# A change to a kernel

A Trainium2 kernel in raw Bass. Each change is traced through the code before it is run; then its result is given, and at the end why.

## The inputs

From the reference program:

~~~python
kernel_name = 'mk_vit_tower_d2_tok_img256_r4_f50cce'
~~~

The reference program's inputs, by name, type and shape:

~~~text
x: float32 [16, 3, 128, 128]
L0_tok_conv_w: float32 [64, 3, 16, 16]
L0_tok_conv_b: float32 [64]
L0_tok_ln_w: float32 [64]
L0_tok_ln_b: float32 [64]
L0_tok_qkv_w: float32 [192, 64]
L0_tok_qkv_b: float32 [192]
L0_tok_proj_w: float32 [64, 64]
L0_tok_proj_b: float32 [64]
L0_tok_ff_w1: float32 [256, 64]
L0_tok_ff_b1: float32 [256]
L0_tok_ff_w2: float32 [64, 256]
L0_tok_ff_b2: float32 [64]
L0_attn_ln_gamma: float32 [64]
L0_attn_ln_beta: float32 [64]
L0_attn_Wq: float32 [64, 64]
L0_attn_bq: float32 [64]
L0_attn_Wk: float32 [64, 64]
L0_attn_bk: float32 [64]
L0_attn_Wv: float32 [64, 64]
L0_attn_bv: float32 [64]
L0_attn_Wpos: float32 [64, 64]
L0_attn_u_bias: float32 [4, 16]
L0_attn_v_bias: float32 [4, 16]
L0_attn_Wout: float32 [64, 64]
L0_attn_bout: float32 [64]
L0_ffn_gate_w: float32 [64, 16]
L0_ffn_gate_b: float32 [16]
L0_ffn_w1: float32 [16, 64, 128]
L0_ffn_b1: float32 [16, 128]
L0_ffn_w2: float32 [16, 128, 64]
L0_ffn_b2: float32 [16, 64]
L0_ffn_gamma: float32 [64]
L0_ffn_beta: float32 [64]
L1_attn_w_qkv: float32 [192, 64]
L1_attn_w_proj: float32 [64, 64]
L1_attn_qn_w: float32 [2]
L1_attn_kn_w: float32 [2]
L1_ffn_ln1_w: float32 [64]
L1_ffn_ln2_w: float32 [64]
L1_ffn_wq: float32 [64, 64]
L1_ffn_wk: float32 [32, 64]
L1_ffn_wv: float32 [32, 64]
L1_ffn_wo: float32 [64, 64]
L1_ffn_router_w: float32 [8, 64]
L1_ffn_w1: float32 [8, 170, 64]
L1_ffn_w2: float32 [8, 64, 170]
L1_ffn_w3: float32 [8, 170, 64]
~~~

## The kernel

This version passes the check below. Parts that the changes do not touch are left out, as marked.

~~~python
from contextlib import ExitStack
import numpy as np
import concourse.bass as bass
# ... lines 4 to 9 stand in the diff
ACT = mybir.ActivationFunctionType
AX = mybir.AxisListType
B, C, IMG, PATCH = 16, 3, 128, 16
D = 64
S = (IMG // PATCH) ** 2
NB = B // 2
NT = NB * S
NQ = NT // 128
KC = C * PATCH * PATCH // 128
FF = 256
E0, F0 = 16, 128
E1, F1 = 8, 170
H1ROWS = E1 * F1
# ... lines 23 to 41 left out
def tower_program(nc, patches, first, second, third, half_consts, moe0_w1, moe0_w2, moe1_w1, moe1_w3, moe1_w2, out):
    with ExitStack() as ctx:
        def sb(name, shape, dt=F32):
            return ctx.enter_context(nc.sbuf_tensor(name, shape, dt))
        sems = {}
# ... lines 47 to 50 left out
        P = [ctx.enter_context(nc.psum_tensor(f"bank{i}", [128, 512], F32)) for i in range(8)]
        pos_scratch = nc.dram_tensor("pos_scratch", [2, NB // 2, 8, (S + 1) * S], F32, kind="Internal").ap()
        xt = sb("xt", [128, KC, 2 * NT])
# ... lines 54 to 61 left out
        for base, names in (("cols0", COL0), ("cols1", COL1), ("cols2", COL2)):
            for i, name in enumerate(names):
# ... lines 64 to 73 stand in the diff
        conv_t, xn0, h0_t, a0_t, h1_t, h2_t = (big(n) for n in ("conv_t", "xn0", "h0_t", "a0_t", "h1_t", "h2_t"))
        centred, xn = big("centred"), big("xn")
        hid = [sb(f"hid{i}", [128, NT]) for i in range(4)]
        pe_b = sb("pe_b", [128, S])
# ... lines 78 to 80 left out
        rout = sb("rout", [128, 16])
        msq = sb("msq", [128, 8])
        minus_half = sb("minus_half", [128, 16])
        q_bd = sb("q_bd", [128, NB, 128])
# ... lines 85 to 91 stand in the diff
        rowmax = [sb(f"rowmax{i}", [128, 8]) for i in range(2)]
        rowsum = [sb(f"rowsum{i}", [128, 32]) for i in range(2)]
# ... lines 94 to 97 left out
        V32 = xt[:, 0:4, :].rearrange("p k n -> p (k n)").rearrange("p (g c) -> p g c", c=32)
        out_ts = [sb(f"out_ts{i}", [128, 512]) for i in range(2)]
# ... lines 100 to 107 stand in the diff
        logit = sb("logit", [128, 8, E0])
        top8 = sb("top8", [128, 8, 8])
# ... lines 110 to 115 left out
        hot = [sb(f"hot{i}", [128, 8, E0]) for i in range(2)]
        gates = sb("gates", [128, 8, E0])
        resid = sb("resid", [128, 8, E0])
        gates3 = sb("gates3", [128, NQ, 128], BF16)
# ... lines 120 to 127 stand in the diff
            return t.rearrange("p (a b) -> p a b", a=n)
        def over(t, n):
            return t.unsqueeze(2).to_broadcast([t.shape[0], t.shape[1], n])
        def each(t, n):
            return t.unsqueeze(1).to_broadcast([t.shape[0], n, t.shape[1]])
# ... lines 133 to 143 left out
            def s(self, what):
                return sems[f"attn_{what}"]
            def wait(self, engine, what, n):
                engine.wait_ge(sems[f"attn_{what}"], self.base[what] + n)
# ... lines 148 to 151 left out
        attn0 = Attn(8, 1.0 / np.sqrt(8.0), V0, w["mask8"],
                     dict(q=2, k_psum=2, k=1, v_psum=1, v=2, keys=8, context=8, context_t=8, context_sb=2))
        attn1 = Attn(4, 1.0 / 8.0, V4, w["mask4"],
                     dict(q=4, k_psum=2, k=1, v_psum=1, v=2, keys=4, context=4, context_t=4, context_sb=1), shift=True)
        attn2 = Attn(8, 1.0 / np.sqrt(2.0), V32, w["maskr"],
                     dict(q=2, k=1, v_psum=1, v=4, context=NB, context_t=NB, context_sb=1), units=4 * NB)
        attn3 = Attn(4, 1.0 / 4.0, V4, w["mask4"],
# ... lines 159 to 165 stand in the diff
                     "pos_psum", "pos_sb", "h3_psum", "h3", "h3_nb", "y_n", "y_turned", "y", "gate_psum", "gap",
                     "egap", "gates", "gates3", "gates_turned", "gates3_turned", "gates_sb",
                     "up0", "gate_b0", "relu0", "hid0", "moe0_out", "z", "z_turned", "h4",
                     "xb_n", "xb_turned", "xb", "qk_psum", "sq", "ms", "root", "qk_n", "qk_turned",
# ... lines 170 to 182 left out
        def _(sp):
            sp.dma_start(pk["first"][:], first).then_inc(sems["first"], 16)
            for k in range(KC):
                sp.dma_start(xt[:, k, :], patches[k]).then_inc(s_x[k], 16)
# ... lines 187 to 199 stand in the diff
                    sp.dma_start(pos_scratch[h, u].rearrange("g (i t) -> i g t", t=S + 1),
                                 pos_sb[u][64 * h:64 * h + 64]).then_inc(s_pos_out[u], 16)
            for u in range(4):
                sp.wait_ge(s_pos_out[u], 32)
# ... lines 204 to 207 left out
            sp.wait_ge(sems["out_ready"], 1)
            sp.dma_start(out, out_n[:]).then_inc(sems["out"], 16)
            sp.wait_ge(sems["out"], 16)
        @block.tensor
        def _(pe):
            mm = nc.tensor.matmul
# ... lines 214 to 217 left out
            def ffn(n, src):
                banks = [P[i] for i in (2, 3, 4, 5)]
                for f in range(2):
                    for h in range(2):
                        lhs = w["up_lo" if h == 0 else "up_hi"][:, 128 * f:128 * f + 128]
                        mm(banks[2 * f + h][:], lhs, src[:], start=True, stop=True).then_inc(sems[f"ffn{n}_up"], 1)
# ... lines 224 to 242 left out
            def turn_probs(a, u):
                a.wait(pe, "probs", u + 1)
                if u >= 2:
                    a.wait(pe, "probs_t", u - 1)
                for x in range(4):
                    last = nc.tensor.transpose(P[2 + u % 2][:, 128 * x:128 * x + 128],
                                               prob[u % 2][:, 128 * x:128 * x + 128], ident)
# ... lines 250 to 256 stand in the diff
                        if u == 0:
                            a.wait(pe, "q", 2)
                        if u >= 2:
                            a.wait(pe, "centred", u - 1)
                        cols = 512 // a.per
                        for n in range(a.per):
                            if a.causal:
                                mm(P[u % 2][:, cols * n:cols * n + cols], identb, w["causal"][:, 0:cols],
                                   start=True, stop=False)
# ... lines 266 to 275 stand in the diff
                            a.wait(pe, "v", 2)
                        if u >= 2:
                            a.wait(pe, "context", u - 1)
                        for x in range(4):
                            b, hp = a.per * u + x // (4 // a.per), x % (4 // a.per)
                            for h in range(2):
                                last = mm(P[4 + u % 2][64 * h:64 * h + 64, wide * x:wide * x + wide],
# ... lines 283 to 289 stand in the diff
                for q in range(NQ):
                    last = mm(dst[:, 128 * q:128 * q + 128], src[:, 128 * q:128 * q + 128], weight,
                              start=True, stop=True)
                last.then_inc(done, 1)
            pe.wait_ge(sems["second"], 16)
            mm(P[6][:, 0:S], w["wpos"][0:64, :], w["pe_s"][0:64, :], start=True, stop=True).then_inc(sems["setup_pos"], 1)
# ... lines 296 to 301 left out
            last.then_inc(sems["conv"], 1)
# ... lines 303 to 309 left out
            attn0.wait(pe, "context_sb", 1)
            mm(P[4][:], w["wq0"], a0_t[:], start=True, stop=True).then_inc(attn0.s("k_psum"), 1)
            mm(P[5][:], w["wk0"], a0_t[:], start=True, stop=True).then_inc(attn0.s("k_psum"), 1)
            values(attn0, a0_t, w["wv0"])
            attention(attn0)
            attn0.wait(pe, "context_sb", 2)
            mm(P[0][:], w["wp0"], ctx_t[:], start=True, stop=True).then_inc(sems["h1_psum"], 1)
# ... lines 317 to 323 left out
            mm(P[4][:], w["wq1"], xa_t[:], start=True, stop=True).then_inc(attn1.s("k_psum"), 1)
            mm(P[5][:], w["wk1"], xa_t[:], start=True, stop=True).then_inc(attn1.s("k_psum"), 1)
# ... lines 326 to 328 left out
            for u in range(4):
                if u >= 2:
                    pe.wait_ge(sems["pos_sb"], u - 1)
# ... lines 332 to 335 left out
            pe.wait_ge(sems["pos_sb"], 4)
# ... lines 337 to 345 left out
            def gates_turn3(dst, wait, done):
# ... lines 347 to 350 left out
                last.then_inc(sems[done], 1)
            pe.wait_ge(sems["gates"], 1)
            for q in range(NQ):
                last = nc.tensor.transpose(P[6][0:32, 128 * q:128 * q + 128],
                                           gates[:, 2 * q:2 * q + 2, :].rearrange("p a b -> p (a b)"), ident)
# ... lines 356 to 363 stand in the diff
                for h in range(2):
                    pe.wait_ge(sems["hid0"], 2 * e + h + 1)
                    last = mm(P[4][64 * h:64 * h + 64, :], w2_sb[:, D * e:D * e + D], gated[(2 * e + h) % 4][:],
                              start=False, stop=(e == E0 - 1), skip_group_check=True)
                return last
            for e in range(E0):
                for h in range(2):
# ... lines 371 to 378 stand in the diff
                       gates_t3[:], start=True, stop=True).then_inc(sems["gate_b0"], 1)
                if e >= 1:
                    down0(e - 1)
            down0(E0 - 1).then_inc(sems["moe0_out"], 1)
# ... lines 383 to 393 left out
            pe.wait_ge(sems["qk_n"], 2)
            for o in range(2):
                for q in range(NQ):
# ... lines 397 to 403 stand in the diff
                    if g == 0:
                        pe.wait_ge(sems["ops2"], 2 * b + 2)
                    if u >= 2:
# ... lines 407 to 416 stand in the diff
                    if u == 0:
# ... lines 418 to 420 left out
                    for x in range(4):
                        last = mm(P[4 + b % 2][32 * x:32 * x + 32, 128 * g:128 * g + 128],
# ... lines 423 to 429 stand in the diff
                    if b >= 1:
                        a.wait(pe, "context", b)
                    for g in range(4):
# ... lines 433 to 439 stand in the diff
            project_n(ctx_t, w["wp2"], P[0], sems["h5_psum"])
# ... lines 441 to 443 left out
            for bank, name in ((4, "wq3"), (5, "wqs3"), (2, "wk3"), (3, "wks3")):
                mm(P[bank][:], w[name], xc_t[:], start=True, stop=True).then_inc(sems["rope_psum"], 1)
# ... lines 446 to 452 left out
            for q in range(NQ):
                last = mm(P[7][:, 16 * q:16 * q + 16], f_t[:, 128 * q:128 * q + 128], w["router"], start=True, stop=True)
# ... lines 455 to 462 stand in the diff
                    pe.wait_ge(sems["hid1"], 2 * t + h + 1)
                    last = mm(P[4][64 * h:64 * h + 64, :], d1_sb[0:rows, D * t:D * t + D],
                              gated[(2 * t + h) % 4][0:rows, :], start=(t == 0), stop=(t == T1 - 1))
                return last
            for t in range(T1):
                rows = min(128, H1ROWS - 128 * t)
                for h in range(2):
# ... lines 470 to 481 stand in the diff
                    down1(t - 1)
# ... lines 483 to 486 left out
        def _(act):
            ac = nc.scalar.activation
            def gelu(n):
                for i in range(4):
                    act.wait_ge(sems[f"ffn{n}_up"], i + 1)
                    ac(hid[i][:], P[2 + i][:], ACT.Gelu_apprx_tanh,
                       bias=col["ff_b1a" if i < 2 else "ff_b1b"]).then_inc(sems[f"ffn{n}_gelu"], 1)
            def even_values(a):
                a.wait(act, "v_psum", 1)
                ac(a.V[0:64, :, 0:a.hd], P[7][0:64, :].rearrange("p (a b) -> p a b", b=a.hd),
# ... lines 497 to 502 stand in the diff
                        if u >= 2:
                            a.wait(act, "mixed", u - 1)
# ... lines 505 to 516 stand in the diff
                attn2.wait(act, "mixed", 4 * b + 4)
                if b >= 2:
                    act.wait_ge(sems["on"], b - 1)
                ac(out_ts[b % 2][:], P[4 + b % 2][:], ACT.Copy).then_inc(sems["ots"], 1)
            act.wait_ge(sems["first"], 16)
            act.wait_ge(sems["conv"], 1)
            ac(conv_t[:], P[0][:], ACT.Identity, bias=col["conv_b"]).then_inc(sems["conv_t"], 1)
            gelu(0)
            act.wait_ge(sems["second"], 16)
            act.wait_ge(sems["zeros"], 5)
            attn0.wait(act, "k_psum", 2)
            ac(k_t[:], P[5][:], ACT.Identity, bias=col["bk0"]).then_inc(attn0.s("k"), 1)
            ac(q_bd[0:64, :, 0:64], heads(P[4][0:64, :], NB), ACT.Identity,
               bias=col["bq0"][0:64]).then_inc(attn0.s("q"), 1)
            even_values(attn0)
            attention(attn0, attn0.units)
            attn0.wait(act, "context_t", attn0.units)
            ac(ctx_t[:], P[6][:], ACT.Identity, bias=col["bv0"]).then_inc(attn0.s("context_sb"), 1)
            gelu(1)
            act.wait_ge(sems["h2_turned"], 1)
            ac(h2_n[:], P[0][:], ACT.Copy).then_inc(sems["h2_n"], 1)
            act.wait_ge(sems["xa_turned"], 1)
            ac(xa_t[:], P[1][:], ACT.Identity, bias=col["beta1"], scale=col["gamma1"]).then_inc(sems["xa"], 1)
# ... lines 540 to 546 left out
            ac(k_t[:], P[5][:], ACT.Identity, bias=col["bk1"]).then_inc(attn1.s("k"), 1)
            even_values(attn1)
            for u in range(4):
                act.wait_ge(sems["pos_psum"], u + 1)
                ac(pos_sb[u][:, :, 1:S + 1], heads(P[2 + u % 2][:], 8), ACT.Copy).then_inc(sems["pos_sb"], 1)
            attention(attn1, attn1.units)
            attn1.wait(act, "context_t", attn1.units)
            ac(ctx_t[:], P[6][:], ACT.Identity, bias=col["bv1"]).then_inc(attn1.s("context_sb"), 1)
            act.wait_ge(sems["third"], 16)
            act.wait_ge(sems["y_turned"], 1)
            ac(y_t[:], P[1][:], ACT.Copy).then_inc(sems["y"], 1)
            act.wait_ge(sems["gap"], 1)
            ac(egap[:], gap[:], ACT.Exp).then_inc(sems["egap"], 1)
            act.wait_ge(sems["gates_turned"], 1)
            ac(gates_t[:], P[6][0:32, :], ACT.Copy).then_inc(sems["gates_sb"], 1)
            UB = [P[0], P[1], P[5], P[6]]
            for i in range(2 * E0):
                act.wait_ge(sems["up0"], i + 1)
                if i >= 2:
# ... lines 566 to 572 stand in the diff
                act.wait_ge(sems["qk_psum"], n + 1)
                ac(sq[:, 512 * n:512 * n + 512], P[2 + n][:], ACT.Square).then_inc(sems["sq"], 1)
# ... lines 575 to 577 left out
            for h in range(2):
                ac(v_out[0:64, :, :, 6 * h:6 * h + 2], v_in[0:64, :, h], ACT.Copy).then_inc(attn2.s("v"), 1)
            act.wait_ge(sems["ms"], 2)
            ac(qk_r, qk_ms, ACT.Sqrt).then_inc(sems["root"], 1)
            act.wait_ge(sems["qk_turned"], 1)
            ac(q_bd[0:64, :, 0:64], heads(P[4][0:64, :], NB), ACT.Copy,
               scale=col["qn"][0:64]).then_inc(attn2.s("q"), 1)
            act.wait_ge(sems["qk_turned"], 2)
            ac(k_t[:], P[5][:], ACT.Copy, scale=col["kn"]).then_inc(attn2.s("k"), 1)
            attention(attn2, N32)
            attn2.wait(act, "context_t", NB)
            ac(ctx_t[:], P[6][:], ACT.Copy).then_inc(attn2.s("context_sb"), 1)
            act.wait_ge(sems["xc_turned"], 1)
            ac(xc_t[:], P[1][:], ACT.Copy, scale=col["ln1"]).then_inc(sems["xc"], 1)
            even_values(attn3)
            attention(attn3, attn3.units)
            attn3.wait(act, "context_t", attn3.units)
            ac(ctx_t[:], P[6][:], ACT.Copy).then_inc(attn3.s("context_sb"), 1)
            act.wait_ge(sems["f_turned"], 1)
            ac(f_t[:], P[1][:], ACT.Copy, scale=col["ln2"]).then_inc(sems["f"], 1)
            act.wait_ge(sems["shift1"], 1)
            ac(resid[:, :, 0:E1], logit[:, :, 0:E1], ACT.Exp).then_inc(sems["exp1"], 1)
            for i in range(2 * T1):
                rows = min(128, H1ROWS - 128 * (i // 2))
                act.wait_ge(sems["a1"], i + 1)
                if i >= 2:
                    act.wait_ge(sems["hid1"], i - 1)
                ac(relu_h[i % 2][0:rows, :], P[i % 2][0:rows, :], ACT.Silu).then_inc(sems["silu1"], 1)
            act.wait_ge(sems["moe1_out"], 1)
            ac(o_t[:], P[4][:], ACT.Copy).then_inc(sems["o_sb"], 1)
        @block.vector
        def _(dve):
            v = nc.vector
            steps = [0]
            def link(ins):
                steps[0] += 1
                ins.then_inc(sems["dve_step"], 1)
                dve.wait_ge(sems["dve_step"], steps[0])
            def link_all(ins):
                steps[0] += 1
                ins.then_inc(sems["dve_step"], 1)
            def moments(src):
                for g in range(8):
                    link_all(v.bn_stats(stats[:, g, :], src[:, D * g:D * g + D]))
                dve.wait_ge(sems["dve_step"], steps[0])
                for g in range(8):
                    link_all(v.bn_aggr(mv[:, g, :], stats[:, g, :]))
                dve.wait_ge(sems["dve_step"], steps[0])
            powers = [0]
            def root(n):
                powers[0] += 1
                dve.wait_ge(sems["rout"], powers[0])
# ... lines 630 to 634 left out
            def double_norm(src, dst, done, eps2):
# ... lines 636 to 640 left out
                scaled(dst, rout[:, 0:8]).then_inc(done, 1)
# ... lines 642 to 645 left out
            def centre_scores(a, u):
                a.wait(dve, "scores", u + 1)
                if u >= 2:
                    a.wait(dve, "probs", u - 1)
                src = P[u % 2][:]
# ... lines 651 to 657 stand in the diff
            def normalise(a, u):
                a.wait(dve, "mixed", u + 1)
                if u >= 2:
                    a.wait(dve, "context_t", u - 1)
                o = P[4 + u % 2][:, 0:8 * (a.hd + 1)].rearrange("p (g d) -> p g d", g=8)
                link(v.reciprocal(rowsum[u % 2][:, 0:8], o[:, :, a.hd]))
# ... lines 664 to 674 stand in the diff
                    link_all(v.tensor_tensor(hot[k][:, :, 0:n], iota, over(topf[:, :, k], n), ALU.is_equal))
                dve.wait_ge(sems["dve_step"], steps[0])
                for k in range(2):
                    link_all(v.tensor_tensor(hot[k][:, :, 0:n], hot[k][:, :, 0:n], over(w12[:, :, k], n), ALU.mult))
                dve.wait_ge(sems["dve_step"], steps[0])
                v.tensor_tensor(gates[:, :, 0:n], hot[0][:, :, 0:n], hot[1][:, :, 0:n],
                                ALU.add).then_inc(sems[done], 1)
                dve.wait_ge(sems[done], 1)
            def split3(n, done):
# ... lines 684 to 686 left out
                r = resid[:, :, 0:n].rearrange("p (q h) e -> p q h e", h=2)
                link(v.tensor_copy(part(0), g))
# ... lines 689 to 694 stand in the diff
            dve.wait_ge(sems["conv_n"], 1)
# ... lines 696 to 699 left out
            scaled(xn0[:], rout[:, 0:8]).then_inc(sems["n0"], 1)
            dve.wait_ge(sems["xn0_turned"], 1)
            dve.wait_ge(sems["pe_b"], 1)
            v.scalar_tensor_tensor(out=heads(h0_t[:], NB), in0=heads(P[2][:], NB), scalar=col["ln_w"],
                                   in1=each(pe_b[:], NB), op0=ALU.mult, op1=ALU.add).then_inc(sems["h0"], 1)
            dve.wait_ge(sems["ffn0_down"], 1)
            v.tensor_scalar(a0_t[:], P[7][:], col["ff_b2"], None, ALU.add).then_inc(attn0.s("context_sb"), 1)
            dve.wait_ge(sems["zeros"], 5)
            attn0.wait(dve, "k_psum", 1)
            v.tensor_scalar(q_bd[64:128, :, 64:128], heads(P[4][64:128, :], NB), col["bq0"][64:128], None,
                            ALU.add).then_inc(attn0.s("q"), 1)
# ... lines 711 to 734 left out
            v.tensor_scalar(rin[:, 0:8], mv[:, :, 1], EPS, None, ALU.add).then_inc(sems["rin"], 1)
# ... lines 736 to 741 stand in the diff
                                 each(w["gate_b"], 8), ALU.add))
            for g in range(8):
                link_all(v.max(top8[:, g, :], logit[:, g, :]))
            dve.wait_ge(sems["dve_step"], steps[0])
            for g in range(8):
                link_all(v.max_index(top8i[:, g, :], top8[:, g, :], logit[:, g, :]))
            v.tensor_tensor(gap[:], top8[:, :, 1], top8[:, :, 0], ALU.subtract).then_inc(sems["gap"], 1)
            dve.wait_ge(sems["dve_step"], steps[0])
# ... lines 750 to 755 left out
            dve.wait_ge(sems["zeros"], 5)
            split3(E0, "gates3")
            dve.wait_ge(sems["gates3_turned"], 1)
            v.tensor_copy(gates_t3[:], P[5][:].bitcast(BF16)[:, 0:NT]).then_inc(sems["gates_sb"], 1)
# ... lines 760 to 764 left out
            v.tensor_tensor(z_t[:], P[4][:], y_t[:], ALU.add).then_inc(sems["z"], 1)
# ... lines 766 to 772 left out
            dve.wait_ge(sems["h3_nb"], 1)
            v.tensor_tensor(h4_n[:], centred[:], h3_nb[:], ALU.add).then_inc(sems["h4"], 1)
# ... lines 775 to 779 left out
            scaled(xn[:], rout[:, 0:8]).then_inc(sems["xb_n"], 1)
            for n in range(2):
                dve.wait_ge(sems["sq"], n + 1)
# ... lines 783 to 793 left out
            for n in range(2):
                v.tensor_tensor(qk_n[:, 2 * n:2 * n + 2].rearrange("p q o (a d) -> p (q o a) d", d=2),
                                P[2 + n][:].rearrange("p (a d) -> p a d", d=2),
                                over(qk_ms[:, 256 * n:256 * n + 256], 2), ALU.mult).then_inc(sems["qk_n"], 1)
# ... lines 798 to 800 left out
            def normalise32(b):
                dve.wait_ge(sems["on"], b + 1)
# ... lines 803 to 811 left out
                dve.wait_ge(sems["dve_step"], steps[0])
                for h in range(2):
                    p = slice(64 * h, 64 * h + 64)
                    of = o[p, :, 6 * h:6 * h + 6].rearrange("p a (o d) -> p a o d", o=2)
                    last = v.tensor_tensor(cn[p], of[:, :, :, 0:2],
                                           rs[p].unsqueeze(3).to_broadcast([64, 16, 2, 2]), ALU.mult)
# ... lines 818 to 827 stand in the diff
            v.tensor_tensor(h5_n[:], P[0][:], h4_n[:], ALU.add).then_inc(sems["h5"], 1)
            dve.wait_ge(sems["h5"], 1)
            moments(h5_n)
            link(v.tensor_scalar(rin[:, 8:16], mv[:, :, 1], EPS, None, ALU.add))
# ... lines 832 to 835 left out
            scaled(xn[:], rout[:, 0:8]).then_inc(sems["xc_n"], 1)
            scaled(x_n[:], rout[:, 8:16]).then_inc(sems["x_n"], 1)
            for i, bank in enumerate((4, 5, 2, 3)):
# ... lines 839 to 841 left out
                if i == 1:
                    dve.wait_ge(sems["dve_step"], steps[0])
# ... lines 844 to 847 left out
            dve.wait_ge(sems["dve_step"], steps[0])
# ... lines 849 to 856 left out
            link(v.tensor_tensor(msq[:], mv[:, :, 0], mv[:, :, 0], ALU.mult))
            link(v.scalar_tensor_tensor(out=rin[:, 0:8], in0=mv[:, :, 1], scalar=1e-6, in1=msq[:], op0=ALU.add,
                                        op1=ALU.add))
# ... lines 860 to 865 stand in the diff
            v.tensor_tensor(logit[:, :, 0:E1], lg, over(gap[:], E1), ALU.subtract).then_inc(sems["shift1"], 1)
            dve.wait_ge(sems["exp1"], 1)
            link(v.tensor_reduce(wsum[:], resid[:, :, 0:E1], AX.X, ALU.add))
            link(v.reciprocal(gap[:], wsum[:]))
            link(v.tensor_tensor(logit[:, :, 0:E1], resid[:, :, 0:E1], over(gap[:], E1), ALU.mult))
            for g in range(8):
                link_all(v.max(top8[:, g, :], logit[:, g, 0:E1]))
            dve.wait_ge(sems["dve_step"], steps[0])
# ... lines 874 to 876 left out
            dve.wait_ge(sems["dve_step"], steps[0])
# ... lines 878 to 882 left out
            dve.wait_ge(sems["half_m"], 2)
            split3(E1, "gates31")
            dve.wait_ge(sems["gates1_turned"], 1)
            v.tensor_copy(gates_t3[:], P[7][:].bitcast(BF16)[:, 0:NT]).then_inc(sems["gates1_sb"], 1)
            for i in range(2 * T1):
                rows = min(128, H1ROWS - 128 * (i // 2))
                dve.wait_ge(sems["silu1"], i + 1)
                dve.wait_ge(sems["b1"], i + 1)
# ... lines 891 to 899 left out
        def _(pool):
            g = nc.gpsimd
            n_pow = [0]
            def power(cols):
                n_pow[0] += 1
                pool.wait_ge(sems["rin"], n_pow[0])
                g.tensor_tensor(rout[:, 0:cols], rin[:, 0:cols], minus_half[:, 0:cols],
                                ALU.pow).then_inc(sems["rout"], 1)
            def keys(a):
                cols = S * a.per
                for u in range(a.units):
# ... lines 911 to 914 left out
                    for n in range(a.per):
                        b = a.per * u + n
                        ins = g.tensor_tensor(
# ... lines 918 to 923 stand in the diff
            g.memset(qv_bd[:], 0.0).then_inc(sems["zeros"], 1)
            pool.wait_ge(sems["zeros"], 3)
            g.memset(V0[0:64, :, 8:9], 1.0).then_inc(sems["zeros"], 1)
            g.memset(V0[64:128, :, 17:18], 1.0).then_inc(sems["zeros"], 1)
            pool.wait_ge(sems["zeros"], 5)
            pool.wait_ge(sems["first"], 16)
            g.tensor_scalar(pe_b[:], w["pe_t"], col["ln_b"], None, ALU.add).then_inc(sems["pe_b"], 1)
            pool.wait_ge(sems["half_m"], 1)
# ... lines 932 to 943 stand in the diff
            power(8)
            pool.wait_ge(sems["h2_n"], 1)
            g.tensor_tensor(heads(h2_nb[:], 8), heads(h2_n[:], 8), each(w["bout"], 8), ALU.add).then_inc(sems["h2_nb"], 1)
# ... lines 947 to 965 stand in the diff
            attn2.wait(pool, "q", 2)
            for b in range(NB):
                if b >= 2:
# ... lines 969 to 982 stand in the diff
            g.memset(gates3[:], 0.0).then_inc(sems["half_m"], 1)
            power(16)
def block_diagonal(a):
    k, n = a.shape
    out = np.zeros((2 * k, 2 * n), a.dtype)
# ... lines 988 to 1004 left out
def lay_out(a):
# ... lines 1006 to 1060 left out
    third = {
        "gate": block_diagonal(a["L0_ffn_gate_w"]), "gate_b": np.tile(a["L0_ffn_gate_b"], (128, 1)),
        "iota": np.tile(np.arange(E0, dtype=f), (128, 1)), "b2": rows128(block_diagonal(a["L0_ffn_b2"])),
        "b1": a["L0_ffn_b1"].T, "gamma": np.tile(a["L0_ffn_gamma"], (128, 1)),
# ... lines 1065 to 1115 left out
~~~

## The check

Each version is built for the chip and then run in the instruction-level simulator with its race detector on. The run must end, and the outputs must be finite and agree with the reference within bounds. A version can fail by a data race, a semaphore race, a deadlock, NaN or inf, wrong values, a read of memory that it has not written, or a refusal by the build. The simulator fills memory that was never written with NaN and refuses most reads of bytes that still belong to an earlier tile.

## Change 1, to the kernel above

~~~diff
--- before.py
+++ after.py
@@ -4,6 +4,7 @@
 from concourse import mybir
 F32 = mybir.dt.float32
 BF16 = mybir.dt.bfloat16
+F32R = mybir.dt.float32r
 U16 = mybir.dt.uint16
 U32 = mybir.dt.uint32
 ALU = mybir.AluOpType
@@ -64,10 +65,12 @@
                 col[name] = w[base][:, i:i + 1]
         ident = w["ident"]
         identb = w["identb"]
-        w1_half = [sb(f"w1_half{h}", [128, E0 * F0]) for h in range(2)]
+        w1_split = [sb(f"w1_split{i}", [128, E0 * F0], F32R) for i in range(2)]
+        raw0 = xt[:, 0:2, :].rearrange("p k n -> p (k n)")
+        raw1 = xt[:, 2:5, :].rearrange("p k n -> p (k n)")[:, 0:2 * H1ROWS]
         w2_sb = sb("w2_sb", [128, E0 * D])
-        u1_half = [sb(f"u1_half{h}", [128, H1ROWS]) for h in range(2)]
-        u3_half = [sb(f"u3_half{h}", [128, H1ROWS]) for h in range(2)]
+        u_split = [sb(f"u_split{i}", [128, 2 * H1ROWS], F32R) for i in range(2)]
+        x_split = [sb(f"x_split{h}", [128, NT], F32R) for h in range(2)]
         d1_sb = sb("d1_sb", [128, T1 * D])
         def big(name):
             return sb(name, [128, NT])
@@ -85,7 +88,7 @@
         qv_bd = sb("qv_bd", [128, NB, 128])
         k_t = big("k_t")
         R = [sb(f"R{i}", [128, 512]) for i in range(2)]
-        L = [sb(f"L{i}", [128, 4, 128]) for i in range(2)]
+        L = [qv_bd[:, 4 * i:4 * i + 4, :] for i in range(2)]
         cen_s = [sb(f"cen_s{i}", [128, 512]) for i in range(2)]
         prob = [sb(f"prob{i}", [128, 512]) for i in range(2)]
         prob_t = [sb(f"prob_t{i}", [128, 512]) for i in range(2)]
@@ -100,8 +103,10 @@
         bqu = sb("bqu", [128, 1])
         bqv = sb("bqv", [128, 1])
         p_pos = sb("p_pos", [128, 4, S])
-        pos_sb = [sb(f"pos_sb{i}", [128, 8, S + 1]) for i in range(4)]
-        shifted = [sb(f"shifted{i}", [128, 8, S]) for i in range(4)]
+        pos_all = sb("pos_all", [128, 4, 8, S + 1])
+        shifted_all = sb("shifted_all", [128, 4, 8, S])
+        pos_sb = [pos_all[:, i] for i in range(4)]
+        shifted = [shifted_all[:, i] for i in range(4)]
         xa_t, h2_n, h2_nb, h3_n, y_n, y_t, z_t = (big(n) for n in ("xa_t", "h2_n", "h2_nb", "h3_n", "y_n", "y_t", "z_t"))
         h3_nb, h4_n, xb_t = (big(n) for n in ("h3_nb", "h4_n", "xb_t"))
         xc_t, x_n, x2_n, fin_n, f_t, o_t, out_n, h5_n = conv_t, xn0, h0_t, a0_t, h1_t, h2_t, h2_n, h2_nb
@@ -120,8 +125,9 @@
         gates_t3 = sb("gates_t3", [128, NT], BF16)
         gates_t = sb("gates_t", [2 * E0, NT])
         relu_h = out_ts
-        sq, qk_ms, qk_r = w1_half[0][:, 0:1024], w1_half[0][:, 1024:1536], w1_half[0][:, 1536:2048]
-        qk_n = w1_half[1][:, 0:1024].rearrange("p (q o c) -> p q o c", q=NQ, o=2)
+        sq = shifted_all[:, 0:2].rearrange("p i g t -> p (i g t)")
+        qk_ms, qk_r = (shifted[i].rearrange("p g t -> p (g t)") for i in (2, 3))
+        qk_n = pos_all[:].rearrange("p i g t -> p (i g t)")[:, 0:1024].rearrange("p (q o c) -> p q o c", q=NQ, o=2)
         rope = [xt[:, 4 + i // 2, NT * (i % 2):NT * (i % 2) + NT] for i in range(4)]
         gated = hid
         def heads(t, n):
@@ -159,7 +165,8 @@
                      dict(q=2, k=1, v_psum=1, v=2, keys=4, context=4, context_t=4, context_sb=1), causal=True)
         N32 = 4 * NB
         for name in ("conv", "conv_t", "conv_n", "n0", "xn0_turned", "h0", "pe_b", "setup_pos", "p_pos", "bias1",
-                     "zeros", "ones", "moe_zeros", "moe1_zeros", "half_m",
+                     "zeros", "ones", "moe_zeros", "w1_split", "u_split", "moe0_down", "moe1_down", "x0_high", "x0_split", "x1_high",
+                     "x1_split", "half_m",
                      "dve_step", "act_step", "pool_step", "rin", "rout", "first", "second", "third", "halfw",
                      "moe0", "moe1", "out",
                      "h1_psum", "h1", "h2", "h2_turned", "h2_n", "h2_nb", "xa_n", "xa_turned", "xa",
@@ -187,13 +194,14 @@
             sp.dma_start(pk["second"][:], second).then_inc(sems["second"], 16)
             sp.dma_start(pk["third"][:], third).then_inc(sems["third"], 16)
             sp.dma_start(pk["half"][:], half_consts).then_inc(sems["halfw"], 16)
+            sp.dma_start(w2_sb[:], moe0_w2).then_inc(sems["moe0_down"], 16)
+            sp.dma_start(d1_sb[:], moe1_w2).then_inc(sems["moe1_down"], 16)
+            sp.wait_ge(sems["conv"], 1)
             for h in range(2):
-                sp.dma_start(w1_half[h][64 * h:64 * h + 64, :], moe0_w1).then_inc(sems["moe0"], 16)
-            sp.dma_start(w2_sb[:], moe0_w2).then_inc(sems["moe0"], 16)
+                sp.dma_start(raw0[64 * h:64 * h + 64, :], moe0_w1).then_inc(sems["moe0"], 16)
             for h in range(2):
-                sp.dma_start(u1_half[h][64 * h:64 * h + 64, :], moe1_w1).then_inc(sems["moe1"], 16)
-                sp.dma_start(u3_half[h][64 * h:64 * h + 64, :], moe1_w3).then_inc(sems["moe1"], 16)
-            sp.dma_start(d1_sb[:], moe1_w2).then_inc(sems["moe1"], 16)
+                sp.dma_start(raw1[64 * h:64 * h + 64, 0:H1ROWS], moe1_w1).then_inc(sems["moe1"], 16)
+                sp.dma_start(raw1[64 * h:64 * h + 64, H1ROWS:2 * H1ROWS], moe1_w3).then_inc(sems["moe1"], 16)
             for u in range(4):
                 sp.wait_ge(sems["pos_sb"], u + 1)
                 for h in range(2):
@@ -250,7 +258,7 @@
                 last.then_inc(a.s("turned"), 1)
             def attention(a):
                 wide = 2 * (a.hd + 1)
-                for step in range(a.units + 3):
+                for step in range(a.units + 4):
                     u = step
                     if u < a.units:
                         a.wait(pe, "keys", u + 1)
@@ -266,10 +274,10 @@
                             last = mm(P[u % 2][:, cols * n:cols * n + cols], q_bd[:, a.per * u + n, :],
                                       R[u % 2][:, cols * n:cols * n + cols], start=not a.causal, stop=True)
                         last.then_inc(a.s("scores"), 1)
-                    u = step - 1
+                    u = step - 2
                     if 0 <= u < a.units:
                         turn_probs(a, u)
-                    u = step - 2
+                    u = step - 3
                     if 0 <= u < a.units:
                         a.wait(pe, "probs_t", u + 1)
                         if u == 0:
@@ -283,7 +291,7 @@
                                           prob_t[u % 2][:, 128 * x + 64 * h:128 * x + 64 * h + 64],
                                           a.V[:, (2 * b + h) * (a.H // 2) + hp, :], start=True, stop=True)
                         last.then_inc(a.s("mixed"), 1)
-                    u = step - 3
+                    u = step - 4
                     if 0 <= u < a.units:
                         context_t(a, u, range(a.per * u, a.per * u + a.per))
             def project_n(src, weight, dst, done):
@@ -356,8 +364,9 @@
             last.then_inc(sems["gates_turned"], 1)
             gates_turn3(P[5], "gates3", "gates3_turned")
             pe.wait_ge(sems["gates_sb"], 2)
-            pe.wait_ge(sems["moe0"], 48)
-            pe.wait_ge(sems["moe_zeros"], 3)
+            pe.wait_ge(sems["moe0_down"], 16)
+            pe.wait_ge(sems["w1_split"], 4)
+            pe.wait_ge(sems["x0_split"], 2)
             mm(P[4][:], w["b2"][0:2 * E0, :], gates_t[:], start=True, stop=False, skip_group_check=True)
             UB = [P[0], P[1], P[5], P[6]]
             def down0(e):
@@ -371,8 +380,10 @@
                     i = 2 * e + h
                     if i >= 4:
                         pe.wait_ge(sems["relu0"], i - 3)
-                    mm(UB[i % 4][:], w1_half[h][:, F0 * e:F0 * e + F0], y_t[:], start=True,
-                       stop=True).then_inc(sems["up0"], 1)
+                    for k in range(2):
+                        last = mm(UB[i % 4][:], w1_split[k][:, F0 * e:F0 * e + F0], x_split[h][:], start=(k == 0),
+                                  stop=(k == 1))
+                    last.then_inc(sems["up0"], 1)
                     if i >= 2:
                         pe.wait_ge(sems["hid0"], i - 1)
                     mm(P[2 + i % 2][:], w["eye3"][:, E0 * h + e:E0 * h + e + 1].to_broadcast([128, 128]),
@@ -397,7 +408,7 @@
                     last = nc.tensor.transpose(P[4 + o][:, 128 * q:128 * q + 128], qk_n[:, q, o, :], ident)
                 last.then_inc(sems["qk_turned"], 1)
             a = attn2
-            for step in range(N32 + 6):
+            for step in range(N32 + 7):
                 u = step
                 if u < N32:
                     b, g = u // 4, u % 4
@@ -407,10 +418,10 @@
                         a.wait(pe, "centred", u - 1)
                     mm(P[u % 2][:], identb, w["causal"], start=True, stop=False)
                     mm(P[u % 2][:], L[b % 2][:, g, :], R[b % 2][:], start=False, stop=True).then_inc(a.s("scores"), 1)
-                u = step - 1
+                u = step - 2
                 if 0 <= u < N32:
                     turn_probs(a, u)
-                u = step - 2
+                u = step - 3
                 if 0 <= u < N32:
                     b, g = u // 4, u % 4
                     a.wait(pe, "probs_t", u + 1)
@@ -423,7 +434,7 @@
                                   V32[:, 16 * b + 4 * g + x, :], prob_t[u % 2][:, 128 * x:128 * x + 128],
                                   start=True, stop=True)
                     last.then_inc(a.s("mixed"), 1)
-                u = step - 4
+                u = step - 5
                 if 0 <= u < N32 and u % 4 == 3:
                     b = u // 4
                     pe.wait_ge(sems["ots"], b + 1)
@@ -433,7 +444,7 @@
                         last = nc.tensor.transpose(P[7][:, 128 * g:128 * g + 128],
                                                    out_ts[b % 2][:, 128 * g:128 * g + 128], ident)
                     last.then_inc(sems["on"], 1)
-                u = step - 5
+                u = step - 6
                 if 0 <= u < N32 and u % 4 == 3:
                     context_t(a, u // 4, [u // 4])
             a.wait(pe, "context_sb", 1)
@@ -455,8 +466,9 @@
             last.then_inc(sems["gate1_psum"], 1)
             gates_turn3(P[7], "gates31", "gates1_turned")
             pe.wait_ge(sems["gates1_sb"], 1)
-            pe.wait_ge(sems["moe1"], 80)
-            pe.wait_ge(sems["moe1_zeros"], 4)
+            pe.wait_ge(sems["moe1_down"], 16)
+            pe.wait_ge(sems["u_split"], 4)
+            pe.wait_ge(sems["x1_split"], 2)
             def down1(t):
                 rows = min(128, H1ROWS - 128 * t)
                 for h in range(2):
@@ -470,12 +482,16 @@
                     i = 2 * t + h
                     if i >= 2:
                         pe.wait_ge(sems["silu1"], i - 1)
-                    mm(P[i % 2][0:rows, :], u1_half[h][:, 128 * t:128 * t + rows], f_t[:], start=True,
-                       stop=True).then_inc(sems["a1"], 1)
+                    for k in range(2):
+                        last = mm(P[i % 2][0:rows, :], u_split[k][:, 128 * t:128 * t + rows], x_split[h][:],
+                                  start=(k == 0), stop=(k == 1))
+                    last.then_inc(sems["a1"], 1)
                     if i >= 2:
                         pe.wait_ge(sems["hid1"], i - 1)
-                    mm(P[2 + i % 2][0:rows, :], u3_half[h][:, 128 * t:128 * t + rows], f_t[:], start=True,
-                       stop=True).then_inc(sems["b1"], 1)
+                    for k in range(2):
+                        last = mm(P[2 + i % 2][0:rows, :], u_split[k][:, H1ROWS + 128 * t:H1ROWS + 128 * t + rows],
+                                  x_split[h][:], start=(k == 0), stop=(k == 1))
+                    last.then_inc(sems["b1"], 1)
                     mm(P[5 + i % 2][0:rows, :], w["sel1"][:, H1ROWS * h + 128 * t:H1ROWS * h + 128 * t + rows],
                        gates_t3[:], start=True, stop=True).then_inc(sems["g1"], 1)
                 if t >= 1:
@@ -497,6 +513,12 @@
                    ACT.Copy).then_inc(a.s("v"), 1)
             def attention(a, units):
                 for step in range(units + 1):
+                    u = step
+                    if u < units:
+                        a.wait(act, "centred", u + 1)
+                        if u >= 2:
+                            a.wait(act, "turned", u - 1)
+                        ac(prob[u % 2][:], cen_s[u % 2][:], ACT.Exp, scale=a.scale).then_inc(a.s("probs"), 1)
                     u = step - 1
                     if 0 <= u < units:
                         a.wait(act, "turned", u + 1)
@@ -505,12 +527,6 @@
                         ac(prob_t[u % 2][:], P[2 + u % 2][:], ACT.Copy).then_inc(a.s("probs_t"), 1)
                         if units == N32 and u % 4 == 1 and u > 4:
                             gather(u // 4 - 1)
-                    u = step
-                    if u < units:
-                        a.wait(act, "centred", u + 1)
-                        if u >= 2:
-                            a.wait(act, "turned", u - 1)
-                        ac(prob[u % 2][:], cen_s[u % 2][:], ACT.Exp, scale=a.scale).then_inc(a.s("probs"), 1)
                 if units == N32:
                     gather(NB - 1)
             def gather(b):
@@ -566,7 +582,7 @@
                     act.wait_ge(sems["hid0"], i - 1)
                 ac(relu_h[i % 2][:], UB[i % 4][:], ACT.Relu,
                    bias=w["b1"][:, i // 2:i // 2 + 1]).then_inc(sems["relu0"], 1)
-            act.wait_ge(sems["moe_zeros"], 8)
+            act.wait_ge(sems["moe_zeros"], 6)
             act.wait_ge(sems["xb_turned"], 1)
             ac(xb_t[:], P[1][:], ACT.Copy).then_inc(sems["xb"], 1)
             for n in range(2):
@@ -651,7 +667,7 @@
                 if a.shift:
                     dve.wait_ge(s_pos_in[u], 32)
                     src = cen_s[u % 2][:]
-                    link(v.tensor_tensor(src, P[u % 2][:], shifted[u][:].rearrange("p g t -> p (g t)"), ALU.add))
+                    link(v.tensor_tensor(src, P[u % 2][:], shifted[u].rearrange("p g t -> p (g t)"), ALU.add))
                 link(v.tensor_reduce(rowmax[u % 2][:], heads(src, 8), AX.X, ALU.max))
                 v.tensor_tensor(heads(cen_s[u % 2][:], 8), heads(src, 8), over(rowmax[u % 2][:], S),
                                 ALU.subtract).then_inc(a.s("centred"), 1)
@@ -664,11 +680,11 @@
                 v.tensor_tensor(ctx_n[u % 2][:, 0:8 * a.hd].rearrange("p (g d) -> p g d", g=8), o[:, :, 0:a.hd],
                                 over(rowsum[u % 2][:, 0:8], a.hd), ALU.mult).then_inc(a.s("context"), 1)
             def attention(a):
-                for step in range(a.units + 2):
+                for step in range(a.units + 3):
                     if step < a.units:
                         centre_scores(a, step)
-                    if step >= 2:
-                        normalise(a, step - 2)
+                    if step >= 3:
+                        normalise(a, step - 3)
             def one_hots(n, done):
                 iota = each(w["iota"][:, 0:n], 8)
                 for k in range(2):
@@ -689,6 +705,16 @@
                 link(v.tensor_tensor(r, g, part(0), ALU.subtract))
                 link(v.tensor_copy(part(1), r))
                 v.tensor_tensor(part(2), r, part(1), ALU.subtract).then_inc(sems[done], 1)
+            def split_x(src, ready, done):
+                dve.wait_ge(sems[ready], 1)
+                for h in range(2):
+                    p = slice(64 * h, 64 * h + 64)
+                    link_all(v.tensor_copy(x_split[h][p, :], src[p, :]))
+                dve.wait_ge(sems["dve_step"], steps[0])
+                for h in range(2):
+                    p, other = slice(64 * h, 64 * h + 64), slice(64 - 64 * h, 128 - 64 * h)
+                    v.tensor_tensor(x_split[h][other, :], src[p, :], x_split[h][p, :].bitcast(F32),
+                                    ALU.subtract).then_inc(sems[done], 1)
             dve.wait_ge(sems["second"], 16)
             dve.wait_ge(sems["setup_pos"], 1)
             v.tensor_tensor(p_pos[:], each(P[6][:, 0:S], 4), over(w["mask4"], S), ALU.mult).then_inc(sems["p_pos"], 1)
@@ -736,6 +762,7 @@
             centre(h3_n[:])
             root(1)
             scaled(y_n[:], rout[:, 0:8]).then_inc(sems["y_n"], 1)
+            split_x(y_t, "y", "x0_split")
             dve.wait_ge(sems["third"], 16)
             dve.wait_ge(sems["gate_psum"], 1)
             link(v.tensor_tensor(logit[:], P[7][:, 0:8 * E0].rearrange("p (g e) -> p g e", g=8),
@@ -818,10 +845,10 @@
                     if h == 0:
                         link_all(last)
                 last.then_inc(attn2.s("context"), 1)
-            for step in range(N32 + 6):
+            for step in range(N32 + 7):
                 if step < N32:
                     centre_scores(attn2, step)
-                u = step - 5
+                u = step - 6
                 if 0 <= u < N32 and u % 4 == 3:
                     normalise32(u // 4)
             dve.wait_ge(sems["h5_psum"], 1)
@@ -860,6 +887,7 @@
             v.tensor_copy(rin[:, 8:16], rin[:, 0:8]).then_inc(sems["rin"], 1)
             root(1)
             v.tensor_tensor(heads(xn[:], 8), heads(x2_n[:], 8), over(rout[:, 0:8], D), ALU.mult).then_inc(sems["f_n"], 1)
+            split_x(f_t, "f", "x1_split")
             dve.wait_ge(sems["gate1_psum"], 1)
             lg = P[7][:, 0:8 * E1].rearrange("p (g e) -> p g e", g=8)
             link(v.tensor_reduce(gap[:], lg, AX.X, ALU.max))
@@ -918,6 +946,17 @@
                             R[u % 2][:, 512 // a.per * n:512 // a.per * (n + 1)].rearrange("p (h j) -> p h j", j=S),
                             each(k_t[:, S * b:S * b + S], a.H), over(a.mask, S), ALU.mult)
                     ins.then_inc(a.s("keys"), 1)
+            def split_weights(raw, split, loaded, n, done):
+                pool.wait_ge(sems[loaded], n)
+                for h in range(2):
+                    p = slice(64 * h, 64 * h + 64)
+                    g.tensor_copy(split[h][p, :], raw[p, :]).then_inc(sems[done], 1)
+                pool.wait_ge(sems[done], 2)
+                for h in range(2):
+                    p = slice(64 * h, 64 * h + 64)
+                    g.tensor_tensor(split[1 - h][p, :], raw[p, :], split[h][p, :].bitcast(F32),
+                                    ALU.subtract).then_inc(sems[done], 1)
+                pool.wait_ge(sems[done], 4)
             g.memset(minus_half[:], -0.5).then_inc(sems["half_m"], 1)
             g.memset(q_bd[:], 0.0).then_inc(sems["zeros"], 1)
             g.memset(V0[:], 0.0).then_inc(sems["zeros"], 1)
@@ -932,12 +971,14 @@
             power(8)
             g.memset(V4[:], 0.0).then_inc(sems["ones"], 1)
             for i in range(4):
-                g.memset(pos_sb[i][:], 0.0).then_inc(sems["ones"], 1)
+                g.memset(pos_sb[i], 0.0).then_inc(sems["ones"], 1)
             pool.wait_ge(sems["ones"], 5)
             g.memset(V4[0:64, :, 16:17], 1.0).then_inc(sems["ones"], 1)
             g.memset(V4[64:128, :, 33:34], 1.0).then_inc(sems["ones"], 1)
             pool.wait_ge(sems["ones"], 7)
             keys(attn0)
+            attn0.wait(pool, "keys", attn0.units)
+            split_weights(raw0, w1_split, "moe0", 32, "w1_split")
             pool.wait_ge(sems["second"], 16)
             g.tensor_tensor(bqv[:], col["bq1"], col["v1"], ALU.add).then_inc(sems["bias1"], 1)
             g.tensor_tensor(bqu[:], col["bq1"], col["u1"], ALU.add).then_inc(sems["bias1"], 1)
@@ -947,19 +988,16 @@
             keys(attn1)
             g.memset(gates3[:], 0.0).then_inc(sems["moe_zeros"], 1)
             power(8)
-            pool.wait_ge(sems["rout"], n_pow[0])
-            for h in range(2):
-                g.memset(w1_half[h][64 - 64 * h:128 - 64 * h, :], 0.0).then_inc(sems["moe_zeros"], 1)
-            pool.wait_ge(sems["moe_zeros"], 3)
             pool.wait_ge(sems["third"], 16)
             g.tensor_tensor(heads(h3_nb[:], 8), heads(h3_n[:], 8), each(w["beta"], 8), ALU.add).then_inc(sems["h3_nb"], 1)
-            pool.wait_ge(sems["conv"], 1)
+            pool.wait_ge(sems["h3_nb"], 1)
+            split_weights(raw1, u_split, "moe1", 64, "u_split")
             g.memset(V32, 0.0).then_inc(sems["moe_zeros"], 1)
-            pool.wait_ge(sems["moe_zeros"], 4)
+            pool.wait_ge(sems["moe_zeros"], 2)
             for h in range(2):
                 g.memset(V32[0:64, :, 6 * h + 2:6 * h + 3], 1.0).then_inc(sems["moe_zeros"], 1)
                 g.memset(V32[64:128, :, 6 * h + 5:6 * h + 6], 1.0).then_inc(sems["moe_zeros"], 1)
-            pool.wait_ge(sems["moe_zeros"], 8)
+            pool.wait_ge(sems["moe_zeros"], 6)
             power(8)
             power(8)
             attn2.wait(pool, "k", 1)
@@ -969,14 +1007,9 @@
                     attn2.wait(pool, "scores", 4 * (b - 1))
                 g.tensor_tensor(heads(R[b % 2][:], 8), each(k_t[:, S * b:S * b + S], 8), over(w["maskr"], S),
                                 ALU.mult).then_inc(sems["ops2"], 1)
-                g.tensor_tensor(L[b % 2][:], each(q_bd[:, b, :], 4), over(w["maskg"], 128),
+                g.tensor_tensor(L[b % 2], each(q_bd[:, b, :], 4), over(w["maskg"], 128),
                                 ALU.mult).then_inc(sems["ops2"], 1)
             power(16)
-            pool.wait_ge(sems["rout"], n_pow[0])
-            for h in range(2):
-                g.memset(u1_half[h][64 - 64 * h:128 - 64 * h, :], 0.0).then_inc(sems["moe1_zeros"], 1)
-                g.memset(u3_half[h][64 - 64 * h:128 - 64 * h, :], 0.0).then_inc(sems["moe1_zeros"], 1)
-            pool.wait_ge(sems["moe1_zeros"], 4)
             keys(attn3)
             pool.wait_ge(sems["x2"], 1)
             g.tensor_tensor(fin_n[:], x2_n[:], h5_n[:], ALU.add).then_inc(sems["fin"], 1)
~~~

### Trace

1. The diff, hunk by hunk.
   - F32R is added. `w1_half`, `u1_half` and `u3_half` become `w1_split` and `u_split`, with new `x_split`. `raw0` and `raw1` are views of `xt`.
   - `L` becomes a view of `qv_bd`; `pos_sb` and `shifted` become views of `pos_all` and `shifted_all`. `sq`, `qk_ms`, `qk_r` and `qk_n` move onto those two.
   - Semaphores: `moe1_zeros` goes; `w1_split`, `u_split`, `moe0_down`, `moe1_down`, `x0_split`, `x1_split` come, along with `x0_high` and `x1_high`, which no printed line uses.
   - SP waits on `conv` before loading raw weights.
   - PE: each pipeline is one step deeper; MoE up matmuls become pairs, k = 0 and 1.
   - ACT: Exp goes before the `prob_t` copy; `moe_zeros` 8 becomes 6.
   - DVE: `normalise` runs one step later, `normalise32` likewise; `split_x` runs twice.
   - Pool: `split_weights` runs twice; the half memsets and their waits go.

2. Shapes and space. NT = 512 and KC = 6, so `xt` holds 6 × 1024 columns. `raw0` is 2048 = E0*F0. `raw1` is the first 2720 of 3072, and 2*H1ROWS = 2720. Per partition `x_split` adds 4096 bytes and the old `L` frees 4096; the split weights replace equal bytes. Net growth is zero.

3. Does the split arithmetic give the product? With h=0, `split[0][0:64]` is the rounded weight and `split[1][0:64]` the remainder. With h=1, `split[1][64:128]` is rounded and `split[0][64:128]` the remainder. So split 0 is [high; low] and split 1 is [low; high]. `x_split[0]` is [xh; xl] and `x_split[1]` is [xl; xh]. For h=0, k=0 gives high·xh + low·xl, and k=1 gives low·xh + high·xl; the sum is the full product. For h=1 the same four terms appear. The former zero halves are no longer needed, since `x_split[h]` holds only half h, as high and low parts, on all 128 rows. The last expert tile has 1360 − 1280 = 80 rows, within both slices.

4. Operand legality. Both matmul operands are F32R, N is 512 in one bank, and k=0 starts while k=1 accumulates, as the Trainium skill's PSUM page asks of a group. All writers of these tiles output F32R. In `split_x` both SBUF inputs start in one quadrant (`src[p]` and `x_split[h][p]`); only the output is in another half, so the VectorE page's hang condition does not apply. Pool's operands are all SBUF.

5. Can the raw loads hit `xt` while conv reads it? `sp.wait_ge(sems["conv"], 1)` precedes them, and conv is incremented on the last conv matmul. The Trainium skill states that matmuls complete in program order. The loads of `xt`, `first` and `second` are issued before that wait, so conv does not depend on anything behind it. Counts: `moe0` 2 × 16 = 32 matches; `moe1` 4 × 16 = 64 matches; each down semaphore is 16.

6. Who overwrites raw data? `V32` is `xt[:, 0:4]`; its memset follows `pool.wait_ge(sems[done], 4)` in the second split, and the first split ended earlier on the same queue with the same wait. The deleted pool wait on `conv` is implied by the `moe0` and `moe1` waits. `rope` uses `xt` rows 4 and 5, of which `raw1` covers 672 columns; DVE writes those after attn2, behind later Pool `rout` results. V0 and V4 are defined on unprinted lines; V0 is memset at the start during the `xt` load, so it is evidently not there; V4's place is not printed.

7. `moe_zeros`: gates3 gives 1, V32 gives 2, four ones columns give 6. Pool waits at 2 and 6, ACT at 6. PE's old wait at 3 is replaced by `w1_split` 4. No DVE wait on `moe_zeros` is printed before `split3`; a wait at 1 would still be met by gates3 first. The rout wait guarded only the removed memsets; the next write is to `h3_nb`.

8. Is `qv_bd` free when `L` is written? Pool waits attn2 `k` 1 and `q` 2, which follow the whole of MoE 0, hence PE's attn1 position matmuls. `L[b % 2]` is rewritten only after `scores` 4*(b−1), as before. The attn3 scores read `q_bd`, not `qv_bd`.

9. Are the position buffers free for `sq` and `qk_n`? DVE's last read of `shifted` comes in attn1, before `centred`, and ACT writes `sq` after the following MoE. The outgoing DMA reads of `pos_all` are waited for by SP with `s_pos_out` 32 before the incoming ones, and DVE waits `s_pos_in` 32 for each u. Extents: 2·8·64 = 1024 for `sq`, 512 each for the other two, and 1024 of 2080 for `qk_n`.

10. Could the deeper pipeline deadlock? At PE step s: scores(s) needs centred(s−2); turn(s−2) needs probs(s−2); mixed(s−3) needs probs_t(s−3); context_t(s−4) needs context(s−4). ACT step s does Exp(s), needing turned(s−2), from PE step s, then prob_t(s−1), needing turned(s−1) from PE step s+1. PE reaches s+1 without it, since mixed(s−3) uses a copy from ACT step s−2. DVE step s needs scores(s), probs(s−2), then mixed(s−3) from PE step s. First trips: scores 0, 1, 2, then turn(0); Exp(0) precedes it. Last: units+3 drains context_t, and DVE ends at units+2. Bank reuse stays guarded by centred, probs_t and context waits.

11. attn2. gather(b) runs in ACT step 4b+6 and needs mixed(4b+3), PE step 4b+6. PE's `on` comes at step 4b+8 and needs that gather. `normalise32(b)` is DVE step 4b+9, after centre(4b+9), whose scores PE issues at step 4b+9 before context_t(b) waits for the result. For b=7: mixed at 34, `on` at 36, context at 37, inside 39 steps.

12. Do the new waits close a cycle? `split_x(y_t)` waits `y`, from ACT after `y_turned`, which follows `y_n`, already incremented. `f` is alike. The `x_split` rewrite for f follows `moe0_out` through `z`. Pool's first split follows its own keys, and scores do not need Pool beyond them; later DVE roots are only delayed. Inside `split_weights`, count 2 orders the copies before the subtractions.

13. No fault is found. The riskiest new access is the weight DMA into `xt` and the V32 memset over it, closed by SP's `conv` wait and Pool's `sems[done]` wait of 4. What remains is a builder rule on F32R outputs and unprinted aliases. The forecast is a pass.

Verdict before the run: it passes the check (chance of passing: 82 in 100).

### Result

The version passed the check.

## Why change 1 passed

A near version failed with a data race:

~~~text
RaceCondition: Serialization hazard (Pool instruction with Q7 core 4 reading SBUF partitions 64-79 then Pool instruction with Q7 core 0 reading SBUF partitions 64-79): the earlier instruction is Pool instruction #28 and engine Pool is only synchronized with Pool instructions through #26 when the current instruction issues; two Q7 cores both reading, or both writing, the same 16 SBUF partitions at the same time can corrupt data and hang the Pool engine (seen on trn2 hardware). Make the Pool engine wait for the earlier instruction's completion before it issues the current one.
Earlier instruction:
[cut]
~~~

From that version to this one:

~~~diff
--- before.py
+++ after.py
@@ -978,4 +978,5 @@
             pool.wait_ge(sems["ones"], 7)
             keys(attn0)
+            attn0.wait(pool, "keys", attn0.units)
             split_weights(raw0, w1_split, "moe0", 32, "w1_split")
             pool.wait_ge(sems["second"], 16)
@@ -990,4 +991,5 @@
             pool.wait_ge(sems["third"], 16)
             g.tensor_tensor(heads(h3_nb[:], 8), heads(h3_n[:], 8), each(w["beta"], 8), ALU.add).then_inc(sems["h3_nb"], 1)
+            pool.wait_ge(sems["h3_nb"], 1)
             split_weights(raw1, u_split, "moe1", 64, "u_split")
             g.memset(V32, 0.0).then_inc(sems["moe_zeros"], 1)
~~~

The easiest place to break was Pool's own queue around `split_weights`. Its second copy, `g.tensor_copy(split[h][p, :], raw[p, :])` with h = 1, starts at partition 64, so Q7 core 0 reads partitions 64-79. A full-height Pool instruction reads those partitions with core 4. The rule comes from the message: two cores must not both read the same 16 partitions at once, so Pool must wait for the earlier instruction's completion.

Before the first split the full-height work is `keys(attn0)`, whose last increment is `ins.then_inc(a.s("keys"), 1)`; `attn0.wait(pool, "keys", attn0.units)` closes it. Before the second split it is the `gates3` memset, `power(8)` and, last, the add into `h3_nb`, which reads `h3_n` at full height; `pool.wait_ge(sems["h3_nb"], 1)` closes it.

The near version lacks exactly these two lines. Its message has core 4, then core 0, reading partitions 64-79, with Pool synchronised only through #26 when #28 is still open. The pair is not named; likely it is the last `keys(attn0)` instruction and the h = 1 copy. Inside the function, `pool.wait_ge(sems[done], 2)` separates the copies from the subtractions and `pool.wait_ge(sems[done], 4)` separates those from later work. The two halves use disjoint partitions.

On a chip. No chip run of this version is shown, and a pass in the simulator leaves that open.

The trace in hindsight. The forecast was right, but the trace never reached the deciding risk. Step 12 treated order inside `split_weights` and noted that it "follows its own keys"; it did not ask whether the full-height Pool instructions had completed before an operand starting at partition 64. Step 13 named "the weight DMA into `xt` and the V32 memset over it" as riskiest; the near run shows the riskier spot was Pool beside Pool, closed by the `keys` and `h3_nb` waits.

The counts 32, 64, 16, 6 and the 39 attn2 steps recount correctly. Steps 6 and 7 rested partly on left-out lines. The pass settles for the simulator the doubts over F32R outputs and unprinted aliases.

To carry over. When a change adds Pool instructions whose operands start at partition 64 beside full-height ones, check that Pool waits for the earlier instruction's completion on both sides, even where the two only read the same partitions.
